# Rescheduled the auxiliary work in the group loop: PSUM block staging, transposes through the shared bank, embedding turns, exponentials and softmax steps

A Trainium2 kernel in raw Bass, reviewed for correctness before it was run.

## The reference

~~~python
import numpy as np
import jax
import jax.numpy as jnp
def _softmax(x, axis=-1):
    return jax.nn.softmax(x, axis=axis)
def _gelu(x):
    return jax.nn.gelu(x, approximate=True)
def _silu(x):
    return jax.nn.silu(x)
def _sigmoid(x):
    return jax.nn.sigmoid(x)
def _layernorm(x, axis=-1, eps=1e-5):
    m = jnp.mean(x, axis=axis, keepdims=True)
    v = jnp.var(x, axis=axis, keepdims=True)
    return (x - m) / jnp.sqrt(v + eps)
def _scatter_add(tgt, idx, src, axis=0):
    return tgt.at[idx].add(src)
def _segment_sum(src, seg, n):
    return jax.ops.segment_sum(src, seg, n)
kernel_name = 'mk_rec_standalone_d1_rec_907489'
def setup_inputs(seed: int = 0):
    np.random.seed(seed)
    _w = jnp.asarray
    def _rec_inputs():
        import jax
        import jax.numpy as jnp
        _rk = jax.random.key(seed)
        r_x = jnp.stack([jax.random.randint(jax.random.fold_in(jax.random.fold_in(_rk, 1), 0), (4096,), 17, 99919, jnp.int32), jax.random.randint(jax.random.fold_in(jax.random.fold_in(_rk, 1), 1), (4096,), 33, 99987, jnp.int32), jax.random.randint(jax.random.fold_in(jax.random.fold_in(_rk, 1), 2), (4096,), 29, 99990, jnp.int32), jax.random.randint(jax.random.fold_in(jax.random.fold_in(_rk, 1), 3), (4096,), 6, 99982, jnp.int32), jax.random.randint(jax.random.fold_in(jax.random.fold_in(_rk, 1), 4), (4096,), 68, 99886, jnp.int32), jax.random.randint(jax.random.fold_in(jax.random.fold_in(_rk, 1), 5), (4096,), 19, 99949, jnp.int32), jax.random.randint(jax.random.fold_in(jax.random.fold_in(_rk, 1), 6), (4096,), 98, 99935, jnp.int32), jax.random.randint(jax.random.fold_in(jax.random.fold_in(_rk, 1), 7), (4096,), 10, 99952, jnp.int32), jax.random.randint(jax.random.fold_in(jax.random.fold_in(_rk, 1), 8), (4096,), 53, 99966, jnp.int32), jax.random.randint(jax.random.fold_in(jax.random.fold_in(_rk, 1), 9), (4096,), 13, 99957, jnp.int32), jax.random.randint(jax.random.fold_in(jax.random.fold_in(_rk, 1), 10), (4096,), 81, 99987, jnp.int32), jax.random.randint(jax.random.fold_in(jax.random.fold_in(_rk, 1), 11), (4096,), 1, 99952, jnp.int32), jax.random.randint(jax.random.fold_in(jax.random.fold_in(_rk, 1), 12), (4096,), 22, 99962, jnp.int32), jax.random.randint(jax.random.fold_in(jax.random.fold_in(_rk, 1), 13), (4096,), 17, 99980, jnp.int32), jax.random.randint(jax.random.fold_in(jax.random.fold_in(_rk, 1), 14), (4096,), 46, 99967, jnp.int32), jax.random.randint(jax.random.fold_in(jax.random.fold_in(_rk, 1), 15), (4096,), 83, 99942, jnp.int32), jax.random.randint(jax.random.fold_in(jax.random.fold_in(_rk, 1), 16), (4096,), 1, 99971, jnp.int32), jax.random.randint(jax.random.fold_in(jax.random.fold_in(_rk, 1), 17), (4096,), 11, 99986, jnp.int32), jax.random.randint(jax.random.fold_in(jax.random.fold_in(_rk, 1), 18), (4096,), 86, 99996, jnp.int32), jax.random.randint(jax.random.fold_in(jax.random.fold_in(_rk, 1), 19), (4096,), 18, 99978, jnp.int32), jax.random.randint(jax.random.fold_in(jax.random.fold_in(_rk, 1), 20), (4096,), 35, 99975, jnp.int32), jax.random.randint(jax.random.fold_in(jax.random.fold_in(_rk, 1), 21), (4096,), 55, 99946, jnp.int32), jax.random.randint(jax.random.fold_in(jax.random.fold_in(_rk, 1), 22), (4096,), 92, 99926, jnp.int32), jax.random.randint(jax.random.fold_in(jax.random.fold_in(_rk, 1), 23), (4096,), 96, 99987, jnp.int32), jax.random.randint(jax.random.fold_in(jax.random.fold_in(_rk, 1), 24), (4096,), 5, 99965, jnp.int32), jax.random.randint(jax.random.fold_in(jax.random.fold_in(_rk, 1), 25), (4096,), 36, 99942, jnp.int32), jax.random.randint(jax.random.fold_in(jax.random.fold_in(_rk, 1), 26), (4096,), 142, 99939, jnp.int32), jax.random.randint(jax.random.fold_in(jax.random.fold_in(_rk, 1), 27), (4096,), 20, 99962, jnp.int32), jax.random.randint(jax.random.fold_in(jax.random.fold_in(_rk, 1), 28), (4096,), 3, 99951, jnp.int32), jax.random.randint(jax.random.fold_in(jax.random.fold_in(_rk, 1), 29), (4096,), 15, 99942, jnp.int32), jax.random.randint(jax.random.fold_in(jax.random.fold_in(_rk, 1), 30), (4096,), 39, 99917, jnp.int32), jax.random.randint(jax.random.fold_in(jax.random.fold_in(_rk, 1), 31), (4096,), 14, 99964, jnp.int32), jax.random.randint(jax.random.fold_in(jax.random.fold_in(_rk, 1), 32), (4096,), 39, 99990, jnp.int32), jax.random.randint(jax.random.fold_in(jax.random.fold_in(_rk, 1), 33), (4096,), 229, 99942, jnp.int32), jax.random.randint(jax.random.fold_in(jax.random.fold_in(_rk, 1), 34), (4096,), 52, 99945, jnp.int32), jax.random.randint(jax.random.fold_in(jax.random.fold_in(_rk, 1), 35), (4096,), 60, 99985, jnp.int32), jax.random.randint(jax.random.fold_in(jax.random.fold_in(_rk, 1), 36), (4096,), 153, 99923, jnp.int32), jax.random.randint(jax.random.fold_in(jax.random.fold_in(_rk, 1), 37), (4096,), 15, 99906, jnp.int32), jax.random.randint(jax.random.fold_in(jax.random.fold_in(_rk, 1), 38), (4096,), 44, 99993, jnp.int32), jax.random.randint(jax.random.fold_in(jax.random.fold_in(_rk, 1), 39), (4096,), 14, 99904, jnp.int32)], axis=1)
        return r_x
    r_x = _rec_inputs()
    def _L0_rec_setup():
        import jax, jax.numpy as jnp
        import numpy as np
        N_VOCAB = 100000
        N_FIELDS = 40
        K = 64
        ATTN = 64
        BATCH = 2048
        key = jax.random.key(seed)
        ks = jax.random.split(key, 9)
        x = jax.random.randint(ks[0], (BATCH, N_FIELDS), 0, N_VOCAB)
        lin_table = jax.random.normal(ks[1], (N_VOCAB, 1), dtype=jnp.float32) * 0.01
        V_table = jax.random.normal(ks[2], (N_VOCAB, K), dtype=jnp.float32) * 0.01
        W1 = jax.random.normal(ks[3], (K, ATTN), dtype=jnp.float32) * (1.0 / np.sqrt(K))
        b1 = jnp.zeros((ATTN,), dtype=jnp.float32)
        W2 = jax.random.normal(ks[4], (ATTN, 1), dtype=jnp.float32) * (1.0 / np.sqrt(ATTN))
        b2 = jnp.zeros((1,), dtype=jnp.float32)
        Wf = jax.random.normal(ks[5], (K, 1), dtype=jnp.float32) * (1.0 / np.sqrt(K))
        bf = jnp.zeros((1,), dtype=jnp.float32)
        return {'x': x, 'lin_table': lin_table, 'V_table': V_table, 'W1': W1, 'b1': b1, 'W2': W2, 'b2': b2, 'Wf': Wf, 'bf': bf}
    _L0_rec_all = _L0_rec_setup()
    _L0_rec_in = {k: v for k, v in _L0_rec_all.items() if k in ('lin_table', 'V_table', 'W1', 'b1', 'W2', 'b2', 'Wf', 'bf', )}
    del _L0_rec_all
    return {
        "r_x": r_x,
        "L0_rec_lin_table": _L0_rec_in["lin_table"],
        "L0_rec_V_table": _L0_rec_in["V_table"],
        "L0_rec_W1": _L0_rec_in["W1"],
        "L0_rec_b1": _L0_rec_in["b1"],
        "L0_rec_W2": _L0_rec_in["W2"],
        "L0_rec_b2": _L0_rec_in["b2"],
        "L0_rec_Wf": _L0_rec_in["Wf"],
        "L0_rec_bf": _L0_rec_in["bf"],
    }
def reference(r_x, L0_rec_lin_table, L0_rec_V_table, L0_rec_W1, L0_rec_b1, L0_rec_W2, L0_rec_b2, L0_rec_Wf, L0_rec_bf):
    import jax
    import jax.numpy as jnp
    def _L0_rec_ref(x, lin_table, V_table, W1, b1, W2, b2, Wf, bf):
        import jax, jax.numpy as jnp
        import numpy as np
        N_VOCAB = 100000
        N_FIELDS = 40
        K = 64
        ATTN = 64
        BATCH = 2048
        linear_part = jnp.sum(lin_table[x], axis=1)
        embd = V_table[x]
        pw = embd[:, :, None, :] * embd[:, None, :, :]
        h = jax.nn.relu(jnp.einsum('bijk,ka->bija', pw, W1) + b1)
        scores = jnp.einsum('bija,ao->bijo', h, W2) + b2
        probs = jax.nn.softmax(scores, axis=2)
        weighted = jnp.sum(probs * pw, axis=2)
        weighted_embd = jnp.sum(weighted, axis=1)
        interaction_part = weighted_embd @ Wf + bf
        return jax.nn.sigmoid(linear_part + interaction_part)[:, 0]
    y = _L0_rec_ref(r_x, L0_rec_lin_table, L0_rec_V_table, L0_rec_W1, L0_rec_b1, L0_rec_W2, L0_rec_b2, L0_rec_Wf, L0_rec_bf)
    return y
_drawn_inputs = setup_inputs
def setup_inputs(seed=0):
    import zlib
    import numpy as np
    out = dict(_drawn_inputs(seed))
    spreads = {'L0_rec_b1': (0.0, 0.8)}
    factors = {'L0_rec_V_table': 8.0, 'L0_rec_W1': 8.0, 'L0_rec_W2': 8.0, 'L0_rec_Wf': 8.0}
    for name, (base, spread) in spreads.items():
        noise = np.random.default_rng([zlib.crc32(name.encode()), seed]).standard_normal(out[name].shape)
        drawn = base * np.exp(spread * noise) if base else spread * noise
        out[name] = jnp.asarray(drawn.astype(out[name].dtype))
    for name, factor in factors.items():
        out[name] = (out[name] * factor).astype(out[name].dtype)
    return out
~~~

## The kernel before

This version passed the check below.

~~~python
from contextlib import ExitStack
import concourse.bass as bass
from concourse import mybir
ALU = mybir.AluOpType
ACT = mybir.ActivationFunctionType
F32 = mybir.dt.float32
F32R = mybir.dt.float32r
I32 = mybir.dt.int32
AX_X = mybir.AxisListType.X
P = 128
BANK = 512
HALVES = 2
def attentional_fm(nc, x_idx, lin_first, lin_last, W1, b1, W2, b2, Wf, bf, out):
    G, _, FH = x_idx.shape
    F = FH // HALVES
    K = W1.shape[0]
    ROW = K + 1
    ND = F // 2 + 1
    NSK = F // 2 - 1
    FPC = BANK // P
    NQ = ND * F // FPC
    CPT = 5
    NT = NQ // CPT
    FPT = CPT * FPC
    TRING = 3
    HRING = 10
    STEP = 4
    NS = -(-NQ // STEP)
    SLOTS = 32 // HALVES
    NB = -(-NS // SLOTS)
    QPAD = NS * STEP
    NET = F // FPC
    FX = F + F // 2
    NTAIL = 18
    SKEW = NSK * 2 * F
    LRING = 2
    SOFTMAX_AT = {5: (0, 1, 2), 9: (3, 4, 5), 13: (6, 7, 8), 16: (9, 10, 11), 19: (12,), 22: (13, 14, 15, 16, 17)}
    whole = {0, NT - 1, *SOFTMAX_AT}
    assert 2 * K == P and NQ % CPT == 0 and NT % TRING == 0 and NT % LRING == 0 and NQ % HRING == 0
    assert F % FPT == 0 and FPT * 2 == F and NQ % 3 == 0
    assert lin_first.shape[1] == lin_last.shape[1] == ROW
    with ExitStack() as ctx:
        def sb(name, shape, dt=F32):
            return ctx.enter_context(nc.sbuf_tensor(name, shape, dt))
        def sem(name):
            return ctx.enter_context(nc.semaphore(name))
        w1_diag = sb("w1_diag", [P, P])
        w1_hi = sb("w1_hi", [P, P], F32R)
        w1_lo = sb("w1_lo", [P, P], F32R)
        w2_slot = sb("w2_slot", [P, SLOTS * 32])
        wf_slot = sb("wf_slot", [P, SLOTS * 32])
        w2_col = sb("w2_col", [P, 1])
        wf_col = sb("wf_col", [P, 1])
        b1_col = sb("b1_col", [P, 1])
        b2_col = sb("b2_col", [P, 1])
        bf_col = sb("bf_col", [P, 1])
        ident = sb("ident", [P, P])
        idx = sb("idx", [P, FH], I32)
        gate = sb("gate", [P, 2])
        raw = sb("raw", [P, F, HALVES * ROW])
        et = sb("et", [P, 2, F * P])
        prod = sb("prod", [P, TRING, FPT * P])
        prod_hi = sb("prod_hi", [P, TRING, FPT * P], F32R)
        prod_lo = sb("prod_lo", [P, LRING, FPT * P], F32R)
        hid = sb("hid", [P, HRING, BANK])
        stage = sb("stage", [P, 2, BANK])
        pair = sb("pair", [P, 2, HALVES, QPAD * FPC])
        back = sb("back", [P, HALVES, SKEW + F])
        mx = sb("mx", [P, 2, HALVES, F])
        mrow = sb("mrow", [P, HALVES, FX])
        zn = sb("zn", [P, 3, 2 * HALVES, F])
        rz = sb("rz", [P, HALVES, F])
        share = sb("share", [P, HALVES, F])
        inter = sb("inter", [P, G * HALVES])
        linear = sb("linear", [P, G * HALVES])
        logit = sb("logit", [P, 2, G * HALVES])
        prob = sb("prob", [P, G * HALVES])
        y_rows = sb("y_rows", [G * HALVES, P])
        ps = ctx.enter_context(nc.psum_tensor("ps", [P, 8, BANK], F32))
        Z, S, D, T = (0, 1, 2), (3, 4), (5, 6), 7
        w_zero = sem("w_zero")
        w_loaded = sem("w_loaded")
        w_ready = sem("w_ready")
        w1_rounded = sem("w1_rounded")
        id_ready = sem("id_ready")
        gate_done = sem("gate_done")
        idx_loaded = sem("idx_loaded")
        first_rows = [sem(f"first_rows{i}") for i in range(NET)]
        gathered = sem("gathered")
        lin_done = sem("lin_done")
        et_done = sem("et_done")
        et_copied = sem("et_copied")
        prod_ready = sem("prod_ready")
        hi_ready = sem("hi_ready")
        lo_ready = sem("lo_ready")
        prod_used = sem("prod_used")
        z_done = sem("z_done")
        hid_ready = sem("hid_ready")
        block_done = sem("block_done")
        block_staged = sem("block_staged")
        sg_done = sem("sg_done")
        sg_copied = sem("sg_copied")
        tail = sem("tail")
        row_max = sem("row_max")
        slot_zero = sem("slot_zero")
        exp_done = sem("exp_done")
        logit_ready = sem("logit_ready")
        prob_ready = sem("prob_ready")
        y_turned = sem("y_turned")
        y_ready = sem("y_ready")
        stored = sem("stored")
        block = ctx.enter_context(nc.Block())
        def wait(eng, s, value):
            if not isinstance(value, int) or value > 0:
                eng.wait_ge(s, value)
        def over_groups(eng, body):
            body(0, True, False)
            with eng.Fori(1, G - 1) as g:
                body(g, False, False)
            body(G - 1, False, True)
        def parity(g):
            return g % 2 if isinstance(g, int) else g & 1
        def skewable(t):
            return t[:, :, 0:SKEW].rearrange("p h (d x) -> p h d x", x=2 * F)
        def skewed(t):
            return t[:, :, F - 1:F - 1 + NSK * (2 * F - 1)].rearrange("p h (d x) -> p h x d", x=2 * F - 1)[:, :, 0:F, :]
        STAGE_AT = {SLOTS * (n + 1): n for n in range(NB - 1)}
        TURN_AT = {29: (0, 0), 30: (0, 1), 34: (1, 0), 35: (1, 1), 50: (2, 0), 51: (2, 1)}
        TURN_LAST_AT = {1: 0, 2: 1}
        ET_AT = {36 + i: i for i in range(NET)}
        LIN_AT = 28
        LOAD_AT = 0
        EXP_AT = {11: 1, 17: 0}
        assert NB == 4 and all(SLOTS * (n + 1) < k < SLOTS * (n + 2) for k, (n, _) in TURN_AT.items())
        def split_before(g, j):
            return g * (NT - len(whole)) + len([t for t in range(j) if t not in whole])
        def rows_there(eng, n):
            if isinstance(n, int) and n == 0:
                for s in first_rows:
                    eng.wait_ge(s, 16 * FPC * HALVES)
            else:
                eng.wait_ge(gathered, n * (16 * FH))
        @block.sync
        def _(sp):
            sp.wait_ge(w_zero, 1)
            for h in range(HALVES):
                half = slice(K * h, K * (h + 1))
                sp.dma_start(w1_diag[half, half], W1).then_inc(w_loaded, 16)
                sp.dma_start(w2_col[half, :], W2).then_inc(w_loaded, 16)
                sp.dma_start(wf_col[half, :], Wf).then_inc(w_loaded, 16)
                sp.dma_start(b1_col[half, :], b1.rearrange("(a o) -> a o", o=1)).then_inc(w_loaded, 16)
            sp.dma_start(b2_col[:], b2.rearrange("(a o) -> a o", o=1).to_broadcast([P, 1])).then_inc(w_loaded, 16)
            sp.dma_start(bf_col[:], bf.rearrange("(a o) -> a o", o=1).to_broadcast([P, 1])).then_inc(w_loaded, 16)
            sp.dma_start(idx[:], x_idx[0]).then_inc(idx_loaded, 16)
            sp.wait_ge(y_ready, 1)
            sp.dma_start(out.rearrange("(c p) -> c p", p=P), y_rows[:]).then_inc(stored, 16)
            sp.wait_ge(stored, 16)
        @block.gpsimd
        def _(pool):
            nc.gpsimd.memset(gate[:], 0.0).then_inc(gate_done, 1)
            pool.wait_ge(gate_done, 1)
            nc.gpsimd.memset(w1_diag[:], 0.0).then_inc(w_zero, 1)
            def gather(g, first=False):
                pool.wait_ge(idx_loaded, g * 16 + 16)
                pool.wait_ge(gate_done, g + 1)
                nc.gpsimd.tensor_tensor(gate[:, 1:2], gate[:, 0:1], gate[:, 0:1], ALU.add).then_inc(gate_done, 1)
                for r in range(FH):
                    nc.gpsimd.indirect_dma_start(
                        out=raw[:, r // HALVES, ROW * (r % HALVES):ROW * (r % HALVES + 1)], out_offset=None,
                        in_=(lin_first, lin_last)[r % HALVES],
                        in_offset=bass.IndirectOffsetOnAxis(ap=idx[:, r:r + 1], axis=0)).then_inc(
                            first_rows[r // (FPC * HALVES)] if first else gathered, 16)
            nc.gpsimd.memset(ident[:], 0.0).then_inc(w_zero, 1)
            pool.wait_ge(w_zero, 2)
            nc.gpsimd.affine_select(out=ident[:], in_=ident[:], compare_op=ALU.not_equal, fill=1.0, base=0,
                                    pattern=[[-1, P]], channel_multiplier=1).then_inc(id_ready, 1)
            gather(0, first=True)
            with pool.Fori(1, G) as g:
                gather(g)
        @block.tensor
        def _(pe):
            def turn_embeddings(n, i):
                if isinstance(n, int) and n == 0:
                    pe.wait_ge(first_rows[i], 16 * FPC * HALVES)
                elif i == 0:
                    pe.wait_ge(gathered, n * (16 * FH))
                    pe.wait_ge(sg_copied, (n - 1) * (4 * NB) + 4 * 2)
                wait(pe, et_copied, n * NET + i)
                for j in range(FPC):
                    f = FPC * i + j
                    mm = nc.tensor.transpose(ps[:, T, P * j:P * (j + 1)], raw[:, f, 1:1 + HALVES * K], ident[:])
                mm.then_inc(et_done, 1)
            def hidden(g, k):
                for q in range(STEP * k, min(STEP * k + STEP, NQ)):
                    j, at = q // CPT, slice(BANK * (q % CPT), BANK * (q % CPT + 1))
                    if q % CPT == 0 and j not in whole:
                        pe.wait_ge(lo_ready, split_before(g, j) + 1)
                    if q >= 3:
                        pe.wait_ge(hid_ready, g * NQ + (q - 2))
                    z = ps[:, Z[q % 3], :]
                    if j in whole:
                        mm = nc.tensor.matmul(z, w1_diag[:], prod[:, j % TRING, at], start=True, stop=True)
                    else:
                        hi, lo = prod_hi[:, j % TRING, at], prod_lo[:, j % LRING, at]
                        nc.tensor.matmul(z, w1_hi[:], hi, start=True, stop=False)
                        nc.tensor.matmul(z, w1_hi[:], lo, start=False, stop=False)
                        mm = nc.tensor.matmul(z, w1_lo[:], hi, start=False, stop=True)
                    mm.then_inc(z_done, 1)
            def dots(g, k):
                n, t = k // SLOTS, k % SLOTS
                if t == 0:
                    wait(pe, block_staged, g * (2 * NB) + 2 * (n - 1))
                for c, q in enumerate(range(STEP * k, min(STEP * k + STEP, NQ))):
                    if q % CPT == 0:
                        pe.wait_ge(prod_ready, g * NT + (q // CPT + 1))
                    mm = nc.tensor.matmul(ps[32 * c:32 * c + 32, D[n % 2], :], wf_slot[:, 32 * t:32 * t + 32],
                                          prod[:, (q // CPT) % TRING, BANK * (q % CPT):BANK * (q % CPT + 1)],
                                          start=(t == 0), stop=(t == slots_of(n, c) - 1))
                    if q % CPT == CPT - 1:
                        mm.then_inc(prod_used, 1)
            def scores(g, k):
                n, t = k // SLOTS, k % SLOTS
                qs = range(STEP * k, min(STEP * k + STEP, NQ))
                pe.wait_ge(hid_ready, g * NQ + (qs[-1] + 1))
                for c, q in enumerate(qs):
                    mm = nc.tensor.matmul(ps[32 * c:32 * c + 32, S[n % 2], :], w2_slot[:, 32 * t:32 * t + 32],
                                          hid[:, q % HRING, :], start=(t == 0), stop=(t == slots_of(n, c) - 1))
                if t == SLOTS - 1 or k == NS - 1:
                    mm.then_inc(block_done, 1)
            def slots_of(n, c):
                return len([k for k in range(SLOTS * n, min(SLOTS * n + SLOTS, NS)) if STEP * k + c < NQ])
            def turn_block(g, n, which, after_et):
                pe.wait_ge(block_staged, g * (2 * NB) + (2 * n + which + 1))
                wait(pe, sg_copied, g * (4 * NB) + (4 * n + 2 * which))
                pe.wait_ge(et_copied, after_et)
                for j in range(FPC):
                    mm = nc.tensor.transpose(ps[:, T, P * j:P * (j + 1)], stage[:, which, P * j:P * (j + 1)], ident[:])
                mm.then_inc(sg_done, 1)
            def body(g, first, last):
                dots(g, 0)
                for k in range(NS):
                    hidden(g, k)
                    if k + 1 < NS - 1:
                        dots(g, k + 1)
                    if k > 0:
                        scores(g, k - 1)
                    if not first and k in TURN_LAST_AT:
                        turn_block(g - 1, NB - 1, TURN_LAST_AT[k], g * NET + NET)
                    if k in TURN_AT:
                        n, which = TURN_AT[k]
                        later = NET if k > max(ET_AT) and not last else 0
                        turn_block(g, n, which, g * NET + (NET + later))
                    if not last and k in ET_AT:
                        turn_embeddings(g + 1, ET_AT[k])
                dots(g, NS - 1)
                scores(g, NS - 1)
            pe.wait_ge(id_ready, 1)
            for i in range(NET):
                turn_embeddings(0, i)
            pe.wait_ge(w_loaded, 16 * (4 * HALVES + 2))
            pe.wait_ge(w_ready, 2 * HALVES + 1)
            over_groups(pe, body)
            for which in range(2):
                turn_block(G - 1, NB - 1, which, G * NET)
            pe.wait_ge(prob_ready, 1)
            nc.tensor.transpose(ps[0:G * HALVES, T, 0:P], prob[:], ident[:]).then_inc(y_turned, 1)
        @block.scalar
        def _(act):
            def copy_embeddings(n, i):
                act.wait_ge(et_done, n * NET + (i + 1))
                home = et[:, bass.ds(parity(n), 1), :].rearrange("p a x -> p (a x)")
                nc.scalar.copy(home[:, BANK * i:BANK * (i + 1)], ps[:, T, :]).then_inc(et_copied, 1)
            def round_tile(g, j):
                act.wait_ge(prod_ready, g * NT + (j + 1))
                wait(act, z_done, g * NQ + CPT * (j - TRING + 1))
                nc.scalar.copy(prod_hi[:, j % TRING, :], prod[:, j % TRING, :]).then_inc(hi_ready, 1)
            def stage_block(g, n):
                act.wait_ge(block_done, g * NB + (n + 1))
                wait(act, sg_done, g * (2 * NB) + 2 * n)
                nc.scalar.copy(stage[:, 0, :], ps[:, S[n % 2], :]).then_inc(block_staged, 1)
                nc.scalar.copy(stage[:, 1, :], ps[:, D[n % 2], :]).then_inc(block_staged, 1)
            def unpack_block(g, n, which):
                slots = min(SLOTS, NS - SLOTS * n)
                act.wait_ge(sg_done, g * (2 * NB) + (2 * n + which + 1))
                if n == 0 and which == 0:
                    wait(act, tail, g * NTAIL)
                src = ps[:, T, :].rearrange("p (i c h t) -> p i c h t", i=FPC, c=STEP, h=HALVES)
                for h in range(HALVES):
                    a = SLOTS * STEP * FPC * n
                    to = pair[:, which, h, a:a + slots * STEP * FPC].rearrange("p (t c i) -> p i c t", c=STEP, i=FPC)
                    if which == 0:
                        nc.scalar.activation(to, src[:, :, :, h, 0:slots], ACT.Identity,
                                             bias=b2_col[:, 0:1]).then_inc(sg_copied, 1)
                    else:
                        nc.scalar.copy(to, src[:, :, :, h, 0:slots]).then_inc(sg_copied, 1)
            def exponentials(g, which):
                if which == 1:
                    act.wait_ge(tail, g * NTAIL + 6)
                    v = skewable(back)[:, :, :, 0:F]
                else:
                    act.wait_ge(tail, g * NTAIL + 7)
                    v = pair[:, 0, :, 0:ND * F]
                nc.scalar.activation(v, v, ACT.Exp).then_inc(exp_done, 1)
            def load_indices(n):
                act.wait_ge(lin_done, n * 1)
                nc.scalar.dma_start(idx[:], x_idx[bass.ds(n, 1)].rearrange("a p f -> (a p) f")).then_inc(idx_loaded, 16)
            def body(g, first, last):
                for k in range(NS):
                    if not last and k == LOAD_AT:
                        load_indices(g + 1)
                    if k == 0:
                        round_tile(g, 1)
                    for q in range(STEP * k, min(STEP * k + STEP, NQ)):
                        act.wait_ge(z_done, g * NQ + (q + 1))
                        nc.scalar.activation(hid[:, q % HRING, :], ps[:, Z[q % 3], :], ACT.Relu,
                                             bias=b1_col[:, 0:1]).then_inc(hid_ready, 1)
                    for j in range(2, NT):
                        if j not in whole and (CPT * (j - 2) + 2) // STEP == k:
                            round_tile(g, j)
                    if k in STAGE_AT:
                        stage_block(g, STAGE_AT[k])
                    if k in TURN_AT:
                        unpack_block(g, *TURN_AT[k])
                    if not first:
                        if k == 0:
                            stage_block(g - 1, NB - 1)
                        if k in TURN_LAST_AT:
                            unpack_block(g - 1, NB - 1, TURN_LAST_AT[k])
                        if k in EXP_AT:
                            exponentials(g - 1, EXP_AT[k])
                    if not last and k in ET_AT:
                        copy_embeddings(g + 1, ET_AT[k])
            act.wait_ge(w_loaded, 16 * (4 * HALVES + 2))
            nc.scalar.copy(w1_hi[:], w1_diag[:]).then_inc(w1_rounded, 1)
            for i in range(NET):
                copy_embeddings(0, i)
            over_groups(act, body)
            stage_block(G - 1, NB - 1)
            for which in range(2):
                unpack_block(G - 1, NB - 1, which)
            exponentials(G - 1, 1)
            exponentials(G - 1, 0)
            act.wait_ge(logit_ready, 1)
            nc.scalar.activation(prob[:], logit[:, 1, :], ACT.Sigmoid, bias=bf_col[:, 0:1]).then_inc(prob_ready, 1)
        @block.vector
        def _(dve):
            def product(g, j):
                d, i0 = (j * FPT) // F, (j * FPT) % F
                if j == 0:
                    dve.wait_ge(et_copied, g * NET + NET)
                wait(dve, prod_used, g * NT + (j - TRING + 1))
                if (j - TRING) % NT in whole:
                    wait(dve, z_done, g * NQ + CPT * (j - TRING + 1))
                home = et[:, bass.ds(parity(g), 1), :].rearrange("p a x -> p (a x)")
                straight = min(FPT, F - i0 - d)
                for a, b, to in ((0, straight, i0 + d), (straight, FPT, 0)):
                    if a < b:
                        ins = nc.vector.tensor_tensor(prod[:, j % TRING, P * a:P * b], home[:, P * (i0 + a):P * (i0 + b)],
                                                      home[:, P * to:P * (to + b - a)], ALU.mult)
                ins.then_inc(prod_ready, 1)
            def rest_of_tile(g, j):
                dve.wait_ge(hi_ready, split_before(g, j) + 1)
                wait(dve, z_done, g * NQ + CPT * (j - LRING + 1))
                dve.wait_ge(prod_ready, g * NT + (j + 1))
                nc.vector.tensor_tensor(prod_lo[:, j % LRING, :], prod[:, j % TRING, :],
                                        prod_hi[:, j % TRING, :].bitcast(F32), ALU.subtract).then_inc(lo_ready, 1)
            def linear_part(n):
                rows_there(dve, n)
                nc.vector.tensor_reduce(linear[:, bass.ds(n * HALVES, HALVES)],
                                        raw[:, :, 0:HALVES * ROW:HALVES * ROW - 1].rearrange("p f h -> p h f"), AX_X,
                                        ALU.add).then_inc(lin_done, 1)
            def diagonals(which, a, b):
                return pair[:, which, :, F * a:F * b].rearrange("p h (d i) -> p h d i", i=F)
            def softmax_step(g, s):
                def after(step):
                    dve.wait_ge(tail, g * NTAIL + (step + 1))
                once, again = skewable(back)[:, :, :, 0:F], skewable(back)[:, :, :, F:2 * F]
                if s == 0:
                    dve.wait_ge(sg_copied, g * (NB * 4) + NB * 4)
                    ins = nc.vector.tensor_copy(once, diagonals(0, 1, NSK + 1))
                elif s == 1:
                    ins = nc.vector.tensor_copy(again, diagonals(0, 1, NSK + 1))
                elif s == 2:
                    ins = nc.vector.tensor_reduce(mx[:, 0], diagonals(0, 0, ND).rearrange("p h d i -> p h i d"), AX_X,
                                                  ALU.max)
                elif s == 3:
                    after(1)
                    ins = nc.vector.tensor_reduce(mx[:, 1], skewed(back), AX_X, ALU.max)
                elif s == 4:
                    after(3)
                    nc.vector.tensor_tensor(mrow[:, :, 0:F], mx[:, 0], mx[:, 1], ALU.max).then_inc(row_max, 1)
                    dve.wait_ge(row_max, g + 1)
                    ins = nc.vector.tensor_copy(mrow[:, :, F:FX], mrow[:, :, 0:FX - F])
                elif s == 5:
                    after(4)
                    row_of = bass.AP(tensor=mrow[:].tensor, offset=1, ap=[[HALVES * FX, P], [FX, HALVES], [1, NSK], [1, F]])
                    ins = nc.vector.tensor_tensor(once, diagonals(0, 1, NSK + 1), row_of, ALU.subtract)
                elif s == 6:
                    after(5)
                    ins = nc.vector.tensor_tensor(diagonals(0, 0, ND), diagonals(0, 0, ND),
                                                  mrow[:, :, 0:F].unsqueeze(2).to_broadcast([P, HALVES, ND, F]),
                                                  ALU.subtract)
                elif s == 7:
                    dve.wait_ge(exp_done, g * 2 + 1)
                    ins = nc.vector.tensor_copy(again, once)
                elif s == 8:
                    after(7)
                    ins = nc.vector.tensor_reduce(zn[:, 1, 0:HALVES], skewed(back), AX_X, ALU.add)
                elif s == 9:
                    after(8)
                    ins = nc.vector.tensor_tensor(once, once, diagonals(1, 1, NSK + 1), ALU.mult)
                elif s == 10:
                    after(9)
                    ins = nc.vector.tensor_copy(again, once)
                elif s == 11:
                    after(10)
                    ins = nc.vector.tensor_reduce(zn[:, 1, HALVES:2 * HALVES], skewed(back), AX_X, ALU.add)
                elif s == 12:
                    dve.wait_ge(exp_done, g * 2 + 2)
                    ins = nc.vector.tensor_tensor(pair[:, 1, :, 0:ND * F], pair[:, 0, :, 0:ND * F],
                                                  pair[:, 1, :, 0:ND * F], ALU.mult)
                elif s == 13:
                    after(12)
                    v = pair[:, :, :, 0:ND * F].rearrange("p w h x -> p (w h) x").rearrange("p w (d i) -> p w i d", i=F)
                    ins = nc.vector.tensor_reduce(zn[:, 0], v, AX_X, ALU.add)
                elif s == 14:
                    after(13)
                    ins = nc.vector.tensor_tensor(zn[:, 2], zn[:, 0], zn[:, 1], ALU.add)
                elif s == 15:
                    after(14)
                    ins = nc.vector.reciprocal(rz[:], zn[:, 2, 0:HALVES])
                elif s == 16:
                    after(15)
                    ins = nc.vector.tensor_tensor(share[:], zn[:, 2, HALVES:2 * HALVES], rz[:], ALU.mult)
                elif s == 17:
                    after(16)
                    ins = nc.vector.tensor_reduce(inter[:, bass.ds(g * HALVES, HALVES)], share[:], AX_X, ALU.add)
                ins.then_inc(tail, 1)
            def body(g, first, last):
                for j in range(NT):
                    product(g, j)
                    if j > 0 and j - 1 not in whole:
                        rest_of_tile(g, j - 1)
                    if not first:
                        for s in SOFTMAX_AT.get(j, ()):
                            softmax_step(g - 1, s)
                    if not last and j == LIN_AT:
                        linear_part(g + 1)
            dve.wait_ge(w1_rounded, 1)
            nc.vector.tensor_tensor(w1_lo[:], w1_diag[:], w1_hi[:].bitcast(F32), ALU.subtract).then_inc(w_ready, 1)
            nc.vector.memset(w2_slot[:], 0.0).then_inc(slot_zero, 1)
            nc.vector.memset(wf_slot[:], 0.0).then_inc(slot_zero, 1)
            dve.wait_ge(slot_zero, 2)
            dve.wait_ge(w_loaded, 16 * (4 * HALVES + 2))
            for slot, col in ((w2_slot, w2_col), (wf_slot, wf_col)):
                for h in range(HALVES):
                    half = slice(K * h, K * (h + 1))
                    to = bass.AP(tensor=slot[:].tensor, offset=K * h * SLOTS * 32 + SLOTS * h,
                                 ap=[[SLOTS * 32, K], [33, SLOTS]])
                    nc.vector.tensor_copy(to, col[half, 0:1].to_broadcast([K, SLOTS])).then_inc(w_ready, 1)
            linear_part(0)
            over_groups(dve, body)
            for s in range(NTAIL):
                softmax_step(G - 1, s)
            dve.wait_ge(tail, G * NTAIL)
            dve.wait_ge(lin_done, G)
            nc.vector.tensor_tensor(logit[:, 1, :], inter[:], linear[:], ALU.add).then_inc(logit_ready, 1)
            dve.wait_ge(y_turned, 1)
            nc.vector.tensor_copy(y_rows[:], ps[0:G * HALVES, T, 0:P]).then_inc(y_ready, 1)
def kernel(**inputs):
    import numpy as np
    import concourse.bacc as bacc
    from concourse.bass_utils import run_bass_kernel_spmd
    x = np.asarray(inputs["r_x"])
    batch, fields = x.shape
    groups = batch // (HALVES * P)
    x = x.reshape(groups, HALVES, P, fields).transpose(0, 2, 3, 1).reshape(groups, P, fields * HALVES)
    V, lin = inputs["L0_rec_V_table"], inputs["L0_rec_lin_table"]
    arrays = {"x_idx": x, "lin_first": np.concatenate([lin, V], axis=1), "lin_last": np.concatenate([V, lin], axis=1)}
    for name in ("W1", "b1", "W2", "b2", "Wf", "bf"):
        arrays[name] = inputs["L0_rec_" + name]
    arrays = {n: np.ascontiguousarray(a) for n, a in arrays.items()}
    nc = bacc.Bacc("TRN2", target_bir_lowering=False, num_devices=1)
    args = [nc.dram_tensor(n, a.shape, mybir.dt.from_np(a.dtype), kind="ExternalInput").ap() for n, a in arrays.items()]
    args.append(nc.dram_tensor("y", (batch,), F32, kind="ExternalOutput").ap())
    attentional_fm(nc, *args)
    r = run_bass_kernel_spmd(nc, [arrays], core_ids=[0])
    return r.results[0]["y"]
~~~

## The change

The change spreads the auxiliary work of each group more evenly over the 53 steps of the main loop. Staging of the last score block, its transposes, the softmax steps and the exponentials all move later. The next group's embedding transposes start earlier and are split around the first block's transposes. The waits that guard the shared transpose bank are now derived from the schedule tables instead of being fixed numbers, and new assertions tie the staging steps to the transpose steps.

~~~diff
--- before.py
+++ after.py
@@ -33,10 +33,10 @@
     FX = F + F // 2
     NTAIL = 18
     SKEW = NSK * 2 * F
     LRING = 2
-    SOFTMAX_AT = {5: (0, 1, 2), 9: (3, 4, 5), 13: (6, 7, 8), 16: (9, 10, 11), 19: (12,), 22: (13, 14, 15, 16, 17)}
-    whole = {0, NT - 1, *SOFTMAX_AT}
+    SOFTMAX_AT = {9: (0, 1, 2), 13: (3, 4, 5), 16: (6, 7, 8), 19: (9, 10, 11), 22: (12,), 23: (13, 14, 15, 16, 17)}
+    whole = {0, 5, 9, 13, 16, 19, 22, NT - 1}
     assert 2 * K == P and NQ % CPT == 0 and NT % TRING == 0 and NT % LRING == 0 and NQ % HRING == 0
     assert F % FPT == 0 and FPT * 2 == F and NQ % 3 == 0
     assert lin_first.shape[1] == lin_last.shape[1] == ROW
     with ExitStack() as ctx:
@@ -123,16 +123,20 @@
         def skewable(t):
             return t[:, :, 0:SKEW].rearrange("p h (d x) -> p h d x", x=2 * F)
         def skewed(t):
             return t[:, :, F - 1:F - 1 + NSK * (2 * F - 1)].rearrange("p h (d x) -> p h x d", x=2 * F - 1)[:, :, 0:F, :]
-        STAGE_AT = {SLOTS * (n + 1): n for n in range(NB - 1)}
-        TURN_AT = {29: (0, 0), 30: (0, 1), 34: (1, 0), 35: (1, 1), 50: (2, 0), 51: (2, 1)}
-        TURN_LAST_AT = {1: 0, 2: 1}
-        ET_AT = {36 + i: i for i in range(NET)}
+        STAGE_AT = {18: 0, 33: 1, 48: 2}
+        STAGE_LAST_AT = 2
+        TURN_AT = {31: (0, 0), 32: (0, 1), 42: (1, 0), 43: (1, 1), 51: (2, 0), 52: (2, 1)}
+        TURN_LAST_AT = {4: 0, 7: 1}
+        ET_AT = {k: i for i, k in enumerate((22, 23, 25, 26, 27, 28, 36, 37, 38, 41))}
         LIN_AT = 28
         LOAD_AT = 0
-        EXP_AT = {11: 1, 17: 0}
-        assert NB == 4 and all(SLOTS * (n + 1) < k < SLOTS * (n + 2) for k, (n, _) in TURN_AT.items())
+        EXP_AT = {17: 1, 21: 0}
+        assert NB == 4 and len(ET_AT) == NET
+        for at, n in STAGE_AT.items():
+            assert SLOTS * (n + 1) <= at < SLOTS * (n + 2) - 1
+            assert all(k < at for k, (m, _) in TURN_AT.items() if m < n) and all(k > at for k, (m, _) in TURN_AT.items() if m == n)
         def split_before(g, j):
             return g * (NT - len(whole)) + len([t for t in range(j) if t not in whole])
         def rows_there(eng, n):
             if isinstance(n, int) and n == 0:
@@ -181,11 +185,13 @@
         def _(pe):
             def turn_embeddings(n, i):
                 if isinstance(n, int) and n == 0:
                     pe.wait_ge(first_rows[i], 16 * FPC * HALVES)
-                elif i == 0:
-                    pe.wait_ge(gathered, n * (16 * FH))
-                    pe.wait_ge(sg_copied, (n - 1) * (4 * NB) + 4 * 2)
+                else:
+                    if i == 0:
+                        pe.wait_ge(gathered, n * (16 * FH))
+                    before = len([k for k in TURN_AT if k < min(k for k in ET_AT if ET_AT[k] == i)])
+                    wait(pe, sg_copied, (n - 1) * (4 * NB) + 2 * before)
                 wait(pe, et_copied, n * NET + i)
                 for j in range(FPC):
                     f = FPC * i + j
                     mm = nc.tensor.transpose(ps[:, T, P * j:P * (j + 1)], raw[:, f, 1:1 + HALVES * K], ident[:])
@@ -247,9 +253,9 @@
                     if not first and k in TURN_LAST_AT:
                         turn_block(g - 1, NB - 1, TURN_LAST_AT[k], g * NET + NET)
                     if k in TURN_AT:
                         n, which = TURN_AT[k]
-                        later = NET if k > max(ET_AT) and not last else 0
+                        later = 0 if last else len([e for e in ET_AT if e < k])
                         turn_block(g, n, which, g * NET + (NET + later))
                     if not last and k in ET_AT:
                         turn_embeddings(g + 1, ET_AT[k])
                 dots(g, NS - 1)
@@ -321,9 +327,9 @@
                         stage_block(g, STAGE_AT[k])
                     if k in TURN_AT:
                         unpack_block(g, *TURN_AT[k])
                     if not first:
-                        if k == 0:
+                        if k == STAGE_LAST_AT:
                             stage_block(g - 1, NB - 1)
                         if k in TURN_LAST_AT:
                             unpack_block(g - 1, NB - 1, TURN_LAST_AT[k])
                         if k in EXP_AT:
~~~

## The check

The check is the build for the chip, then a run in the instruction-level simulator with its race detector on. The run must end, and the outputs must be finite and agree with the reference within bounds. The ways it can end:

A. it passes
B. a data race: two accesses to the same memory (SBUF, PSUM or DRAM) that nothing orders, a PSUM bank conflict among them
C. a semaphore race: a wait that different increments can meet, or an increment or clear that is not ordered with a wait and can change what the wait sees
D. deadlock or hang: instructions wait on each other for ever, whether the build finds the cycle, the simulator stops, or the run times out
E. NaN or inf turns up in an output or on the way
F. wrong values: finite, but they differ from the reference by more than the check allows
G. a read of memory that was never written or still holds another tile's data, or an access out of bounds
H. the build refuses the kernel: no space, an operand or instruction that the hardware rules do not allow, or a check of the builder such as low-precision accumulation
I. the chip stops the program with an error

## The review, before the run

The shapes give G=16, F=40, NQ=210, NT=42, NS=53, NB=4, SLOTS=16 and NET=10. `whole` is written out but is the same set as before, so `split_before`, the hi/lo rings and the `z_done` guards in `product` are unchanged.

**Bank T (7), the place that deserves the least trust.** PE order in a middle group is: last block at k=4 and 7, ET0–5 at 22–28, (0,0) and (0,1) at 31 and 32, ET6–9 at 36–41, (1,x) at 42 and 43, (2,x) at 51 and 52. ACT drains in the same order. Each unpack adds 2 to `sg_copied`.
- k=4 waits for `sg_copied` (g-1)*16+12, and k=7 for +14.
- ET0–5 have `before`=0, so they wait for g*16, which means the last block is fully unpacked. `et_copied` n*NET+i covers the previous embedding tile.
- (0,0) at k=31 has `later`=6 and waits for `et_copied` g*10+16.
- ET6–9 have `before`=2 and wait for g*16+4, after both unpacks of block 0.
- (1,0) at k=42 waits for `et_copied` g*10+20 and `sg_copied` g*16+4.
- In group 0 the `sg_copied` wait for ET0–5 is 0 and is skipped; `et_copied` 10 covers the initial turns. The last group uses `later`=0.

**S and D banks.** `dots` at t==0 waits for `block_staged` g*8+2(n-1). PE needs block 3 of g-1 at k=15 (staged at ACT k=2), block 0 at k=31 (staged at 18) and block 1 at k=47 (staged at 33). ACT reads one parity while PE writes the other. `scores` follows that `dots` in PE order.

**`stage` buffer.** `wait(act, sg_done, g * (2 * NB) + 2 * n)` needs block 0 turned before ACT k=33 (31, 32), block 1 before 48 (42, 43), block 2 before the next k=2 (51, 52), and block 3 before 18 (4, 7). All hold.

**Deadlock, DVE against ACT and PE.**
- j=9: `rest_of_tile(8)` already needs ACT k=8. Step 0 needs only the unpack at k=7, and PE there needs lo tile 6 and product 7.
- j=16: step 7 needs the exponential at ACT k=17. Its relu needs `hidden(17)`, hence lo tile 14, made at j=15. Tail 6 comes from j=13.
- j=22: product 22 needs z of q=99, so PE k=24. That passes ET0 and ET1, which need ACT k=22. The exponential at ACT k=21 needs tail 7, from j=16.
- j=23 is not in `whole`, but tile 22 is, so no `rest_of_tile` runs there. Product 23 needs `dots(26)` at PE k=25.
- ACT k=31 waits for tail g*18, completed at j=23. Its relu there already needs lo tile 25, made at j=26.

**`pair`, `back`, `mx`.** Unpack (0,0) waits for all 18 steps of the earlier group. Step 0 waits for all 16 unpack increments, so reuse is ordered. The `after` chain is untouched. `exponentials(…, 0)` needs step 6, the last DVE write of that half before it.

**`raw` and `idx`.** The gather for g+1 starts after `load_indices` at ACT k=0, which follows `lin_done` and the last embedding copy of g. ET0 at k=22 waits for the full `gathered` total. An earlier turn can stall on the DMA but cannot form a cycle, because Pool depends on neither the current group's PE nor DVE progress.

**`et` parity.** The copy at ACT k=22 overwrites group g-1's half. ACT has already waited on `z_done` values of g, which lie behind `prod_ready` of g and thus behind every g-1 product.

**Hidden ring.** z of step k is issued after `scores(k-2)`, which clears q up to 4k-5; slot reuse needs only 4k-7.

**Tail of the kernel.** Block 3 of group 15 is staged after block 2 is turned at k=52. `et_copied` ends at 160 = G*NET.

**Build.** `ET_AT` has 10 entries. The new assertions hold: 16≤18<31, 32≤33<47, 48≤48<63, and the turns lie on the proper sides. The symbolic wait expressions have the same form as before. Arithmetic, operands and layouts are unchanged, so values should match the version that passed.

Chances: A 93%, B 2%, C 1%, D 2%, E 0.3%, F 0.7%, G 0.4%, H 0.5%, I 0.1%.

Forecast: A.

## The result

The version passed the check.

## Which parts matter

Each of these was run through the same check:

- the change without its part at lines 37 to 38 (from `SOFTMAX_AT = {5: (0, 1, 2), 9: (3, 4, 5), 13: (6, 7, 8), 16: (9, 10, 1`) of the kernel before: deadlocked ("DeadlockException: Deadlock detected! / simulate(): machine quiescent with 20 timeline(s) still parked — deadlock: /   core 0 I-2306: parked on DeviceAcquire { device: Engine { engine: PE, component: WAIT_STAGE }, role: OTHER, parts: DeviceParts { mask: 65535, mode: 0 } }")
- the change without its part at lines 185 to 187 (from `elif i == 0:`) of the kernel before: deadlocked ("DeadlockException: Deadlock detected! / simulate(): machine quiescent with 10 timeline(s) still parked — deadlock: /   core 0 I-1197: parked on SemWait { wait: SyncWait { sync_type: semaphore, id: 130, ant_name: Some("sg_copied"), wait_mode: sem_ge_imm, wait_value: Some(8), wait_reg: None }, receive_overhead_ns: 12 }")

## Why

The version passes. The two listed runs show that the moved positions do not work with the old softmax table or with the old wait rule.

**Softmax positions (DVE against ACT).** Step 0 waits for all 16 unpack increments of the group before: `dve.wait_ge(sg_copied, g * (NB * 4) + NB * 4)`. The last two of these come from the unpack now placed at ACT k=7 by `TURN_LAST_AT = {4: 0, 7: 1}`. In DVE order, step 0 now sits at j=9, after product 9 and `rest_of_tile(8)`. That call already needs `round_tile(8)`, which runs at ACT k=8 because (5·6+2)//4 = 8. Step 0 therefore asks nothing of ACT beyond what DVE already waits for.

The run with the old table at lines 37 to 38 deadlocked. The old and new `whole` name the same eight tiles, so only the positions differ. There, step 0 is at j=5 and precedes product 6 on DVE. On ACT, `round_tile(6)` is at k=5, since (5·4+2)//4 = 5, and it precedes the unpack at k=7. ACT at k=5 waits on `prod_ready` for product 6; DVE at j=5 waits for ACT k=7. This closes in group 1, the first group with `first` false. The tool line names only a PE wait stage, so this cycle is read from the code.

The old table has a second clash of the same kind. Step 7 at j=13 waits for the exponential at ACT k=17, while `round_tile(14)` at ACT k=15 needs product 14. By this reading that run never reached it. In the new table step 7 is at j=16, and ACT up to k=17 needs products through tile 15 and lo tile 14, both made by j=15.

**Embedding turns (PE against ACT).** `ET_AT` now starts at k=22, ahead of the first block's turns at k=31 and 32. The new rule, `wait(pe, sg_copied, (n - 1) * (4 * NB) + 2 * before)`, counts the turns that precede each tile: 0 for tiles 0–5, 2 for tiles 6–9.

With the old `elif i == 0:` branch, tile 0 in group 0 waits for 0·16 + 4·2 = 8. The unpacks that raise `sg_copied` to 8 are at ACT k=31, 32, 42 and 43. Each needs a PE transpose that stands behind the blocked k=22 wait in PE order. The tool line matches: `sg_copied` with `wait_value: Some(8)` and an immediate.

**Turns behind embedding copies.** At k=31 `later` is 6, so PE waits for `et_copied` at g·10+16. The old rule would give 0 there, because 31 is not above `max(ET_AT)` = 41, and would lose the explicit guard on bank T. PE's `hid_ready` waits in `hidden(31)` do reach a relu of ACT k=31, later in ACT order than the copy at k=28. Whether the race detector would accept that as enough is not run. Dropping `0 if last` would ask for 166 in the last group, where the total is 160; not run.

**Staging.** Banks S and D are reused only after `block_staged`. PE k=15 needs block 3 from ACT k=2, k=31 needs block 0 from k=18, and k=47 needs block 1 from k=33. The `sg_done` wait protects `stage`: each buffer is turned before its next staging.

The runs do not isolate the `later` rule, the staging moves or the exponential positions, and they show no timing.

## On a chip

The pass does not show whether the new schedule is faster, and no chip run is shown. PE writes bank 7 while ACT reads it at other times; the Trainium skill's page on PSUM says an overlap there raises an error and spoils data. In the group loop that bank is ordered by waits on `et_done`, `et_copied`, `sg_done` and `sg_copied`, not by timing.

## The review in hindsight

The forecast of A was right. Two of its steps match the listed runs. One was the count for bank T, "ET0–5 have `before`=0, so they wait for g*16". The old constant there is exactly what hung in the second run.

The other was the line "j=9: `rest_of_tile(8)` already needs ACT k=8", which shows that step 0 adds no wait ahead of DVE's own progress. The same method with j=5 gives the cycle of the first run.

The review named bank T as the place to trust least. The first run shows that the softmax positions mattered as well: the old table deadlocks with the new turn positions. It checked the positions j=9, 16, 22 and 23 one by one but did not say how early each step could stand. It also did not separate explicit waits on bank T from order that PE already gets through `hid_ready`.

## What to carry to other kernels

When work is moved in a hand-synchronised loop, place each new wait in its engine's order and find the instruction that satisfies it in the other engine's order. Then check that nothing before that instruction needs something after the wait. A wait total written as a constant, such as `4 * 2`, encodes the old order and can hang the engine on its own later work; here the total had to be recounted when the turns moved. Consumers may have to move with their producers: with the unpack at k=7, the old softmax table hung.
